# A change to a kernel

A Trainium2 kernel in raw Bass. Each change is traced through the code before it is run; then its result is given, and at the end why.

## The inputs

From the reference program:

~~~python
kernel_name = 'mk_flamingo_gated_d2_seqx_r4_af06a6'
~~~

The reference program's inputs, by name, type and shape:

~~~text
x: float32 [2, 1024, 256]
ctx_2048: float32 [2, 77, 512]
mask_BxS2_if0: int32 [2, 77]
g_xattn: float32 [2]
g_ffn: float32 [2]
L0_xattn_W_in: float32 [256, 256]
L0_xattn_b_in: float32 [256]
L0_xattn_g_res: float32 [256]
L0_xattn_g_init: float32 [512]
L0_ffn_Wr: float32 [256, 8]
L0_ffn_br: float32 [8]
L0_ffn_W1: float32 [8, 256, 1024]
L0_ffn_b1: float32 [8, 1024]
L0_ffn_W2: float32 [8, 1024, 256]
L0_ffn_b2: float32 [8, 256]
L1_xattn_w_qkv: float32 [768, 256]
L1_xattn_w_proj: float32 [256, 256]
L1_xattn_b_proj: float32 [256]
L1_ffn_gate_w: float32 [32, 256]
L1_ffn_w1: float32 [32, 256, 192]
L1_ffn_w3: float32 [32, 256, 192]
L1_ffn_w2: float32 [32, 192, 256]
L1_ffn_e_bias: float32 [32]
~~~

## The kernel

This version passes the check below. Parts that the changes do not touch are left out, as marked.

~~~python
from contextlib import ExitStack, contextmanager
import numpy as np
import concourse.bass as bass
from concourse import mybir
F32 = mybir.dt.float32
BF16 = mybir.dt.bfloat16
F16 = mybir.dt.float16
U32 = mybir.dt.uint32
I32 = mybir.dt.int32
ALU = mybir.AluOpType
ACT = mybir.ActivationFunctionType
AX = mybir.AxisListType
P = 128
B, S, D = 2, 1024, 256
DK = D // P
NTOK = B * S
NTILE = NTOK // P
TPB = S // P
CL, CD = 77, 512
HB = 512
# ... lines 21 to 26 left out
HEADS, HD = 16, D // 16
GH = 4
NGRP = B * HEADS // GH
KEYS = CL + S
MT = 1 + TPB
QB = (0, 0, 1, 1, 0, 2)
KB = (0, 1, 0, 1, 2, 0)
XCH = 4
CNTB, DEPB = 4, 3
QROWS = len(QB) * HD
AROWS = QROWS + 3
# ... lines 38 to 58 left out
YG_AT = XG_AT + XRING * D * 4
# ... lines 60 to 63 left out
class Chain:
    def __init__(self, eng, sem, carrier=None):
        self.eng, self.sem, self.base, self.k, self.it, self.per, self.carrier = eng, sem, 0, 0, None, 0, carrier
# ... lines 67 to 74 left out
    def turns(self, it, per, times):
        self.base, self.k, self.it, self.per = self.base + self.k, 0, it, per
        yield
        assert self.k == per, (self.k, per)
        self.base, self.k, self.it = self.base + per * times, 0, None
# ... lines 80 to 98 left out
def make_env(nc, ctx, a, out):
# ... lines 100 to 107 left out
    e.sem = new_semaphore
# ... lines 109 to 140 left out
    e.ps = ctx.enter_context(nc.psum_tensor("ps", [P, 8, HB], F32))
# ... lines 142 to 145 left out
    e.qp = dram("q_parts", [3, D, NTOK], BF16)
    e.kp = dram("k_parts", [3, D, B, KEYS], BF16)
# ... lines 148 to 189 left out
def prepare(e):
    nc, a, ps = e.nc, e.a, e.ps
    sem = e.sem
# ... lines 193 to 223 left out
    iota_t = e.xg[:].rearrange("p a b -> p (a b)")[0:CL, 0:S]
# ... lines 225 to 236 left out
    with nc.Block() as block:
        @block.sync
        def _(sp):
            def load(dst, src, loaded):
                sp.dma_start(dst, src, allow_slow_non_contiguous=True).then_inc(loaded, 16)
# ... lines 242 to 247 left out
            for c in range(XCH):
                tiles = slice(c * NTILE // XCH, (c + 1) * NTILE // XCH)
# ... lines 250 to 257 left out
        def _(pool):
# ... lines 259 to 265 left out
            g.iota(iota_t, pattern=[[1, S]], base=0, channel_multiplier=0, allow_small_or_imprecise_dtypes=True)
# ... lines 267 to 270 left out
            for k, w in enumerate(decay):
# ... lines 272 to 282 left out
        def _(pe):
            def turns(first, end):
                for n in range(first, end):
                    src, rows = turn[n][0:2]
                    if n >= NTR:
                        pe.wait_ge(tr_done, n - NTR + 1)
                    nc.tensor.transpose(ps[:, TRB + n % NTR, 0:rows], src, e.ident[0:rows, 0:rows]).then_inc(tr_raw, 1)
# ... lines 290 to 299 left out
            for b in range(B):
                pe.wait_ge(begun_ready, b + 1)
                for h in range(S // HB):
                    nc.tensor.matmul(ps[0:CL, CNTB + 2 * b + h, :], counts_bc[:, b, :], begun[:, b, h * HB:(h + 1) * HB], start=True, stop=True)
        @block.scalar
        def _(act):
            def copies(first, end):
                for n in range(first, end):
                    rows, dst, scale = turn[n][1:]
                    act.wait_ge(tr_raw, n + 1)
                    if scale is None:
                        nc.scalar.activation(dst, ps[:, TRB + n % NTR, 0:rows], ACT.Copy).then_inc(tr_done, 1)
                    else:
                        nc.scalar.activation(dst, ps[:, TRB + n % NTR, 0:rows], ACT.Copy, scale=scale).then_inc(tr_done, 1)
# ... lines 314 to 323 left out
        def _(dve):
# ... lines 325 to 339 left out
            ch(v.tensor_scalar(wrap, bidx, 0.0, float(S), ALU.is_lt, ALU.mult))
# ... lines 341 to 344 left out
            ch(v.tensor_reduce(copies, same, AX.X, ALU.add))
# ... lines 346 to 401 left out
def chunk_moments(ch, v, e, c):
    tiles = slice(c * CHUNK, (c + 1) * CHUNK)
# ... lines 404 to 410 left out
def chunk_shift(ch, v, e, c):
    tiles = slice(c * CHUNK, (c + 1) * CHUNK)
# ... lines 413 to 415 left out
def mix_and_score(e):
    nc, ps, sem = e.nc, e.ps, e.sem
    xn_ready, xT_raw, xT_ready = sem("mix_xn_ready"), sem("mix_xT_raw"), sem("mix_xT_ready")
# ... lines 419 to 426 left out
    XB, ZB, MB, LB = 0, 2, 4, 6
# ... lines 428 to 435 left out
    with nc.Block() as block:
# ... lines 437 to 447 left out
        def _(dve):
# ... lines 449 to 451 left out
            for b in range(B):
                ch(v.tensor_scalar(e.plug[0:CL, b * S:(b + 1) * S], ps[0:CL, CNTB + 2 * b:CNTB + 2 * b + 2, :].rearrange("p a b -> p (a b)"), -1.0, 0.0, ALU.add, ALU.max))
# ... lines 454 to 481 left out
        def _(pe):
            for s in range(STEPS_ALL):
                i = s
                if i < NTILE:
                    pe.wait_ge(xn_ready, i + 1)
                    if i >= 2:
                        pe.wait_ge(xT_ready, i - 1)
                    for k in range(DK):
                        last = nc.tensor.transpose(ps[:, XB + i % 2, k * P:(k + 1) * P], xn[:, i % U, k * P:(k + 1) * P], e.ident[:])
                    last.then_inc(xT_raw, 1)
                j = s - LAG
                if 0 <= j < NTILE:
                    pe.wait_ge(xT_ready, j + 1)
# ... lines 495 to 521 left out
        def _(act):
            for s in range(STEPS_ALL):
# ... lines 524 to 529 left out
                if 0 <= j < NTILE:
# ... lines 531 to 533 left out
                    nc.scalar.activation(xT[:, j % 2, :, :].rearrange("p k t -> p (k t)"), ps[:, XB + j % 2, 0:D], ACT.Copy).then_inc(xT_ready, 1)
# ... lines 535 to 552 left out
def route(e, layer):
    nc, ps, sem = e.nc, e.ps, e.sem
# ... lines 555 to 577 left out
    assert layer == 0 or free[0][1] >= E1_SCRATCH
# ... lines 579 to 604 left out
    with nc.Block() as block:
# ... lines 606 to 644 left out
        def _(dve):
# ... lines 646 to 680 left out
            if layer == 0:
                dve.wait_ge(act_out, 1)
                ch(v.tensor_reduce(tot, w, AX.X, ALU.add))
# ... lines 684 to 698 left out
            for k in range(kk):
                ch(v.tensor_tensor(work, chosen[:, k], place, ALU.mult))
                ch(v.tensor_reduce(slot[:, :, k], work, AX.X, ALU.add))
# ... lines 702 to 720 left out
            ch(v.tensor_reduce(first, below, AX.X, ALU.add))
# ... lines 722 to 753 left out
def move_tiles0(e, pool, gathered, tcol_ready, y_ready, y_stored):
# ... lines 755 to 762 left out
    def scatter(j, r):
        if isinstance(j, int) and j < 0:
# ... lines 765 to 767 left out
        if not (isinstance(j, int) and j == 0):
# ... lines 769 to 787 left out
def experts0_to_router1(e):
    nc, ps, sem = e.nc, e.ps, e.sem
    gathered = [sem(f"e0_gathered{r}") for r in range(RING0)]
    x_turned, xT_ready = sem("e0_x_turned"), sem("e0_xT_ready")
# ... lines 792 to 797 left out
    assert ZEROS * (NT0 - 1) == NT1 * D
# ... lines 799 to 803 left out
    XB, HB0, YB = 0, 1, 5
    def at_least(j, n):
        return not isinstance(j, int) or j >= n
# ... lines 807 to 811 left out
    with nc.Block() as block:
# ... lines 813 to 818 left out
        def _(sp):
            def body(j, r, turn, first, last):
# ... lines 821 to 824 left out
                if isinstance(j, int) and j == 0:
# ... lines 826 to 835 left out
        def _(pe):
# ... lines 837 to 839 left out
            def turn_x(j, r, turn):
                pe.wait_ge(gathered[r], turn * 16 + 16)
                for k in range(DK):
                    last = nc.tensor.transpose(ps[:, XB, k * P:(k + 1) * P], e.xg[:, r, k * P:(k + 1) * P], e.ident[:])
                last.then_inc(x_turned, 1)
            def up(j, r, turn):
                pe.wait_ge(w1_in[r % 2], turn * (RING0 // 2 * 16) + (r // 2 + 1) * 16)
                pe.wait_ge(xT_ready, j + 1)
# ... lines 848 to 876 left out
        def _(act):
            def copy_x(j, r):
                act.wait_ge(x_turned, j + 1)
                nc.scalar.activation(xT[:, r % 2].rearrange("p k t -> p (k t)"), ps[:, XB, 0:D], ACT.Copy).then_inc(xT_ready, 1)
# ... lines 881 to 895 left out
        def _(dve):
# ... lines 897 to 904 left out
            def next_column(j, r):
                if not isinstance(j, int) or j + RING0 < NT0:
                    dve.wait_ge(x_turned, j + 1)
                    token_column(e, dve, j + RING0, r, tcol_ready)
            def body(j, r, turn, first, last):
# ... lines 910 to 917 left out
                if not first:
                    out(j - 1, (r - 1) % RING0, turn if r else turn - 1, isinstance(j, int) and j <= RING0)
# ... lines 920 to 928 left out
def experts1(e):
    nc, ps, sem = e.nc, e.ps, e.sem
# ... lines 931 to 933 left out
    x_turned, xT_ready = sem("e1_x_turned"), sem("e1_xT_ready")
# ... lines 935 to 939 left out
    gate_step, summed, added, stored = sem("e1_gate_step"), sem("e1_summed"), sem("e1_added"), sem("e1_stored")
# ... lines 941 to 944 left out
    assert o <= E1_SCRATCH
    XB, GB, UB, YB = 0, 2, 4, 6
# ... lines 947 to 953 left out
    rows = [e.carve(at, [D]) for at in range(YG_AT, LOGITS1_AT - D * 4 + 1, D * 4)]
    rows += [e.carve(at, [D], base=e.scr) for at in range(E1_SCRATCH, NTILE * D * 4, D * 4)]
    rows += [e.xg[:, r, :] for r in range(RING1)]
    rows += [e.carve(LOGITS1_AT + n * D * 4, [D]) for n in range(2)]
    assert len(rows) >= NQ, len(rows)
    def yg(i, k):
        return rows[k * NTILE + i]
    def chunk(j, n):
        return ps[:, GB + j % 2, 0:P] if n == 0 else ps[:, UB + j % 2, (n - 1) * P:n * P]
    with nc.Block() as block:
# ... lines 964 to 1004 left out
        def _(pe):
            def turn_x(j):
                pe.wait_ge(gathered[j % XRING], j // XRING * 16 + 16)
                for k in range(DK):
                    last = nc.tensor.transpose(ps[:, XB + j % 2, k * P:(k + 1) * P], xg[:, j % XRING, k * P:(k + 1) * P], e.ident[:])
                last.then_inc(x_turned, 1)
            def gate_up(j, r):
                pe.wait_ge(w13_in[r], j // RING1 * 32 + 32)
                pe.wait_ge(xT_ready, j + 1)
# ... lines 1014 to 1018 left out
            def down(j):
# ... lines 1020 to 1023 left out
                for k, n in enumerate((IA, IB_PAD)):
# ... lines 1025 to 1046 left out
        def _(act):
            def copy_x(j):
# ... lines 1049 to 1051 left out
                nc.scalar.activation(xT[:, j % 2].rearrange("p k t -> p (k t)"), ps[:, XB + j % 2, 0:D], ACT.Copy).then_inc(xT_ready, 1)
# ... lines 1053 to 1064 left out
            for i in range(NTILE):
                act.wait_ge(added, i + 1)
                act.dma_start(o[:, i, :], e.x[:, i, :]).then_inc(stored, 16)
            act.wait_ge(stored, 16 * NTILE)
        @block.vector
        def _(dve):
# ... lines 1071 to 1085 left out
            for k in range(kk):
                ins = v.tensor_reduce(w[:, :, k], scores[:, k].rearrange("p (i e) -> p i e", e=E1), AX.X, ALU.add)
            ch(ins)
            ch(v.tensor_reduce(tot, w, AX.X, ALU.add))
# ... lines 1090 to 1092 left out
            v.tensor_reduce(latest, ps[0:NQ, YB, 0:P], AX.X, ALU.max).then_inc(need_max, 1)
# ... lines 1094 to 1105 left out
            for j in range(NT1 - 2, NT1 + RING1):
                out(j)
            def add(i, k):
                done = (k * NTILE + i) - NTILE + 1
                if k > 0:
                    dve.wait_ge(summed, done)
                v.scalar_tensor_tensor(e.x[:, i, :], yg(i, k), e.gate[:, i, k:k + 1], e.x[:, i, :], ALU.mult, ALU.add).then_inc(summed if k < kk - 1 else added, 1)
            for k in range(kk):
                for p in range(NTILE // 2):
                    dve.wait_ge(got[k][p], 32)
                    add(2 * p, k)
                    add(2 * p + 1, k)
def attention_buffers(e):
    def place(start, end):
        at = [start]
        def buf(shape, dt=F32):
            got = e.carve(at[0], shape, dt)
            at[0] += int(np.prod(shape)) * (2 if dt in (BF16, F16) else 4)
            assert at[0] <= end, (at[0], end)
            return got
        return buf
    k_at = TOP - GH * (KEYS + 1) * 2
    assert k_at >= e.free0
    q_aug0 = place(e.b2_at, e.wqkv_at)([2, GH, HB], BF16)
    k_aug0 = place(k_at, TOP)([GH, KEYS + 1], BF16)
    v_at = ATT0 + B * MT * D * 4
    e.v_all = place(ATT0, v_at)([B, MT, D])
    buf = place(v_at, e.b2_at)
    e.xn_a = buf([4, D]); e.xT_a = buf([2, DK, HB]); e.parts = [buf([4, 3, HB], BF16), e.carve(0, [4, 3, HB], BF16, base=e.scr)]; e.left = buf([4, HB])
    buf = place(v_at, e.b2_at)
    e.q_aug = [q_aug0, buf([2, GH, HB], BF16)]
    e.k_aug = [k_aug0, buf([GH, KEYS + 1], BF16)]
    prob1 = buf([GH, HB])
    e.v_g = [buf([MT, GH, HD + 1]) for _ in range(2)]
    e.oT = buf([HB])
    buf = place(e.wqkv_at, k_at)
    e.prob = [buf([GH, HB]), prob1]
    e.mx = buf([2 * GH, TPB // 2, 3]).rearrange("p (c h) t k -> p c h t k", c=2); e.row_max = buf([GH, TPB // 2]); e.neg_all = buf([P], BF16); e.rest = buf([GH, TPB // 2]); e.negT = buf([P], BF16)
    e.neg = e.neg_all[:, 0:3 * GH * TPB // 2].rearrange("p (n h t) -> p n h t", n=3, h=GH)
    e.rec = buf([TPB // 2, GH])
    e.sums = buf([TPB // 2, GH, HD + 1])
    e.att = e.carve(0, [NTILE, D], base=e.scr)
def combine_and_project(e, y_ready, y_stored):
    nc, ps, sem, a = e.nc, e.ps, e.sem, e.a
    step, var_ready, std_ready, shift_ready = (sem("qkv_" + n) for n in ("step", "var", "std", "shift"))
    xn_ready, xT_raw, xT_ready, v_raw, v_done = (sem("qkv_" + n) for n in ("xn_ready", "xT_raw", "xT_ready", "v_raw", "v_done"))
    unit_raw, part0, left1, part1, unit_done = (sem("qkv_" + n) for n in ("unit_raw", "part0", "left1", "part1", "unit_done"))
# ... lines 1153 to 1158 stand in the diff
    kp = e.kp.rearrange("c (k p) b t -> k p b c t", p=P)
    SCALE = (float(HD) ** -0.5, 1.0)
    XB, VB, UB = 0, 2, 4
    kk = K0
    got = [sem(f"qkv_got{i}") for i in range(NTILE)]
    summed, added = sem("qkv_summed"), sem("qkv_added")
    yg = e.carve(YG0, [NTILE, kk, D])
    wturn = later_turns(e)
    w_raw, w_done = sem("qkv_w_raw"), sem("qkv_w_done")
    NTR = 4
    def gpsimd(pool):
        def third_parts(c, w):
            for n in range(4):
                pool.wait_ge(part1, (c + 1) * 4 + n + 1)
                nc.gpsimd.tensor_tensor(e.parts[c % 2][:, n, 2, 0:w], e.left[:, n, 0:w], e.parts[c % 2][:, n, 1, 0:w], ALU.subtract).then_inc(unit_done, 1)
        third_parts(-1, CL)
        for c in range(CH):
            third_parts(c, HB)
    def sync(sp):
        sp.wait_ge(y_stored, 16 * NT0)
        y = e.y[0][0:NTOK * kk, :].rearrange("(k i p) d -> p i k d", k=kk, p=P)
        for i in range(NTILE):
            sp.dma_start(yg[:, i, :, :], y[:, i, :, :]).then_inc(got[i], 16)
        for n in range(4):
            sp.wait_ge(unit_done, n + 1)
# ... lines 1184 to 1194 stand in the diff
                pe.wait_ge(w_done, n - NTR + 1)
            nc.tensor.transpose(ps[:, XB + n % NTR, 0:rows], src, e.ident[0:rows, 0:rows]).then_inc(w_raw, 1)
        pe.wait_ge(w_done, len(wturn))
        pe.wait_ge(y_ready, NT0)
        for n in range(4):
            nc.tensor.transpose(ps[:, UB + n, 0:CL], e.ctx[:, n // DK, (n % DK) * P:(n % DK + 1) * P], e.ident[0:CL, 0:CL]).then_inc(unit_raw, 1)
        def turn(c):
            for u in range(U):
                i = c * U + u
                pe.wait_ge(xn_ready, i + 1)
                if i >= 2:
                    pe.wait_ge(xT_ready, i - 1)
# ... lines 1207 to 1216 stand in the diff
                for k in range(DK):
                    last = nc.tensor.matmul(ps[:, VB + i % 2, 0:D], e.xT_a[:, c % 2, k, u * P:(u + 1) * P], e.wqkvT[:, k, 2 * D:3 * D], start=(k == 0), stop=(k == DK - 1))
                last.then_inc(v_raw, 1)
            if c + 1 < CH:
                turn(c + 1)
            for n in range(4):
                pe.wait_ge(left1, c * 4 + n + 1)
# ... lines 1224 to 1229 stand in the diff
            nc.scalar.activation(dst, ps[:, XB + n % NTR, 0:rows], ACT.Copy).then_inc(w_done, 1)
        def root(c):
            act.wait_ge(var_ready, c + 1)
            nc.scalar.activation(e.std[:, c * CHUNK:(c + 1) * CHUNK], e.ve[:, c * CHUNK:(c + 1) * CHUNK], ACT.Sqrt).then_inc(std_ready, 1)
        def norm(c):
            act.wait_ge(shift_ready, c + 1)
            for u in range(U):
                i = c * U + u
                if c > 0:
                    act.wait_ge(xT_raw, i - U + 1)
                nc.scalar.activation(e.xn_a[:, u, :], e.x[:, i, :], ACT.Identity, scale=e.rstd[:, i:i + 1], bias=e.shift[:, i:i + 1]).then_inc(xn_ready, 1)
        def copy(c):
            for u in range(U):
                i = c * U + u
                act.wait_ge(xT_raw, i + 1)
                nc.scalar.activation(e.xT_a[:, c % 2, :, u * P:(u + 1) * P], ps[:, XB + i % 2, 0:D].rearrange("p (k t) -> p k t", k=DK), ACT.Copy).then_inc(xT_ready, 1)
        def first_parts(c, w):
            for n in range(4):
                i = (c + 1) * 4 + n
                act.wait_ge(unit_raw, i + 1)
                if c > 0:
                    act.wait_ge(stored[c % 2][n], (c + 1) // 2 * 16)
                nc.scalar.activation(e.parts[c % 2][:, n, 0, 0:w], ps[:, UB + n, 0:w], ACT.Copy, scale=SCALE[n // DK] if c >= 0 else 1.0).then_inc(part0, 1)
        def second_parts(c, w):
            for n in range(4):
                act.wait_ge(left1, (c + 1) * 4 + n + 1)
                nc.scalar.activation(e.parts[c % 2][:, n, 1, 0:w], e.left[:, n, 0:w], ACT.Copy).then_inc(part1, 1)
        first_parts(-1, CL)
        second_parts(-1, CL)
        for c in range(2):
            root(c)
            norm(c)
            copy(c)
        for c in range(CH):
            first_parts(c, HB)
            if c + 2 < CH:
                root(c + 2)
            second_parts(c, HB)
            if c + 2 < CH:
                norm(c + 2)
                copy(c + 2)
    def vector(dve):
        v = nc.vector
        ch = Chain(dve, step)
        for b in range(B):
            v.tensor_copy(e.v_all[0:CL, b, 0, :], e.ctx[:, b, D:2 * D])
        v.tensor_scalar(e.bproj, e.bproj, e.tg[:, 1:2], None, ALU.mult)
        def combined(c, tiles):
            for i in tiles:
                dve.wait_ge(got[i], 16)
                v.scalar_tensor_tensor(e.x[:, i, :], yg[:, i, 0, :], e.gate[:, i, 0:1], e.x[:, i, :], ALU.mult, ALU.add).then_inc(summed, 1)
            for i in tiles:
                dve.wait_ge(summed, i + 1)
                v.scalar_tensor_tensor(e.x[:, i, :], yg[:, i, 1, :], e.gate[:, i, 1:2], e.x[:, i, :], ALU.mult, ALU.add).then_inc(added, 1)
            for i in tiles:
                dve.wait_ge(added, i + 1)
                ins = v.bn_stats(e.stats[:, i, :], e.x[:, i, :])
            if i % CHUNK == CHUNK - 1:
                ch(ins)
                chunk_moments(ch, v, e, c).then_inc(var_ready, 1)
        def shifts(c):
            dve.wait_ge(std_ready, c + 1)
            chunk_shift(ch, v, e, c).then_inc(shift_ready, 1)
        def left(c, n, w):
            dve.wait_ge(part0, (c + 1) * 4 + n + 1)
            if c >= 0:
# ... lines 1296 to 1304 stand in the diff
            left(-1, n, CL)
        for c in range(2):
            i = c * CHUNK
            combined(c, (i, i + 1))
            combined(c, (i + 2, i + 3))
            shifts(c)
        values(0)
        for c in range(CH):
            i = (c + 2) * CHUNK
# ... lines 1314 to 1326 stand in the diff
                values(c + 1)
    programs = Memory()
    programs.v_done, programs.left1, programs.unit_raw = v_done, left1, unit_raw
    programs.gpsimd, programs.sync, programs.tensor, programs.scalar, programs.vector = gpsimd, sync, tensor, scalar, vector
    return programs
def store_chunk(e, sp, c):
    qp = e.qp.rearrange("c (k p) t -> k p c t", p=P)
    kp = e.kp.rearrange("c (k p) b t -> k p b c t", p=P)
    b, t0 = divmod(c * HB, S)
    for n in range(4):
        sp.wait_ge(e.unit_done, (c + 1) * 4 + n + 1)
        dst = qp[n, :, :, c * HB:(c + 1) * HB] if n < DK else kp[n - DK, :, b, :, CL + t0:CL + t0 + HB]
# ... lines 1339 to 1347 stand in the diff
        sp.dma_start(e.q_aug[u][rows, 0, :, :], qv[cq, gg, :, :, bass.ds(b * S, HB)]).then_inc(e.loaded[u], 16)
# ... lines 1349 to 1358 stand in the diff
LATE, NEXT, AHEAD = 0, 1, 2
HALF_AT, PREV_AT = MT + 1, 1
INVERT = 3
SPREAD = (2, 3, 4, 4, 3, 4, 3, 4, 4, 3, 3, 4, 4, 3, 4, 4, 4, 4)
SPLIT_AT = {LATE: 5, NEXT: 14}
BEFORE = 3 * GH
SPREAD_FIRST = (3, 3, 3, 3, 4, 4) + (4,) * 12
SPLIT_AT_FIRST = {LATE: 6, NEXT: 14}
def attend(e, project):
    nc, ps, sem = e.nc, e.ps, e.sem
# ... lines 1369 to 1375 stand in the diff
    bias_added, pad_set = sem("at_bias_added"), sem("at_pad_set")
# ... lines 1377 to 1382 stand in the diff
        if isinstance(g, int) and g == 0:
            return PROLOGUE
        return g * PER_GROUP + (HT + HT // 2)
    def maxima_before(g):
        if isinstance(g, int) and g == 0:
            return MAXES + BEFORE
        return g * (2 * MAXES) + (MAXES + MAXES // 2)
    def groups(eng, body):
        for g in range(NGRP):
            body(g, g % 2, g == 0, g == NGRP - 1)
    def key_rows(mt):
        return (0, CL) if mt == 0 else (CL + (mt - 1) * P, P)
    def half(which, g, u):
        return (g, u, 1) if which == LATE else (g + 1, 1 - u, which - NEXT)
    def maxima_at(s, first, last):
        spread = SPREAD_FIRST if first else SPREAD
        late = MAXES - BEFORE if first else MAXES // 2
        for pos in range(sum(spread[:s]), sum(spread[:s + 1])):
            which = LATE if pos < late else NEXT if pos < late + MAXES else AHEAD
            if not (last and which != LATE):
                yield pos, which, pos + MAXES - late if which == LATE else pos - late - (which - NEXT) * MAXES
    def split_at(s, first, last):
        return [which for which, at in (SPLIT_AT_FIRST if first else SPLIT_AT).items() if at == s and not (last and which != LATE)]
    def odds_at(s, first, last):
        for which in split_at(s - 1, first, last):
            yield "turn", which, 0
        for pos, which, n in maxima_at(s, first, last):
            if n % (2 * GH) == 2 * GH - 1:
                yield "ctx", which, n // (2 * GH)
        if s == PREV_AT and not first:
            yield "half", 1, 0
        if s == HALF_AT:
            yield "half", 0, 0
    class Odds:
        def __init__(self):
            self.base, self.n = 0, 0
        def at(self, base):
            self.base, self.n = base, 0
        def next(self):
            self.n += 1
            return self.base + (self.n - 1)
    def projections_stored(eng):
        for n in range(2):
            for unit in range(4):
                eng.wait_ge(e.qkv_stored[n][unit], 16 * (NTOK // HB // 2 + n))
    def sync(sp):
        def maxima(g, u, c):
            sp.wait_ge(negT_ready, g * 2 + (1 + c))
            for n in range(3):
                sp.dma_start(e.q_aug[u][QROWS + n:QROWS + n + 1, c].rearrange("o h (t n) -> o (h t) n", n=P),
                             e.negT[n * GH * HT:(n + 1) * GH * HT, :]).then_inc(max_in[c], 16)
        store_chunk(e, sp, NTOK // HB - 1)
        projections_stored(sp)
        maxima(0, 0, 0)
        def body(g, u, first, last):
            if not last:
                if not first:
                    sp.wait_ge(s_raw, g * (GH * STEPS))
                load_group(e, sp, g + 1, 1 - u)
# ... lines 1442 to 1447 left out
    def gpsimd(pool):
# ... lines 1449 to 1451 left out
        pool.wait_ge(e.unit_done, 4 * (NTOK // HB + 1))
        for u in range(2):
            ch(g_.memset(e.v_g[u][:, :, :, HD:HD + 1], 1.0))
        ch(g_.memset(e.neg_all, 0.0))
        def values(g, u):
            b, gg = batch_of(g)
            cols = e.v_all[:, b, :, bass.ds(gg * (GH * HD), GH * HD)]
            g_.tensor_copy(e.v_g[u][0:CL, 0, :, 0:HD], cols[0:CL, 0, :].rearrange("p (h r) -> p h r", h=GH)).then_inc(v_ready, 1)
            for mt in range(1, MT):
                pool.wait_ge(v_ready, g * MT + mt)
                pool.sem_inc(carrier, 1)
                g_.tensor_copy(e.v_g[u][:, mt, :, 0:HD], cols[:, mt, :].rearrange("p (h r) -> p h r", h=GH)).then_inc(v_ready, 1)
# ... lines 1464 to 1466 left out
            ch(g_.tensor_scalar(e.rest, e.row_max, -1.0, None, ALU.mult))
            ch(g_.tensor_scalar(e.neg[:, 0], e.rest, 1.0, None, ALU.mult))
            ch(g_.tensor_tensor(e.rest, e.rest, e.neg[:, 0], ALU.subtract))
            ch(g_.tensor_scalar(e.neg[:, 1], e.rest, 1.0, None, ALU.mult))
            g_.tensor_tensor(e.neg[:, 2], e.rest, e.neg[:, 1], ALU.subtract).then_inc(neg_ready, 1)
        def normalise(b, gg, c, count):
            pool.wait_ge(half_inverted, count)
            pool.sem_inc(carrier, 1)
            for t in range(HT):
                ins = g_.tensor_tensor(e.att[:, b * TPB + (c * HT + t), bass.ds(gg * (GH * HD), GH * HD)].rearrange("p (h r) -> p h r", h=GH),
                                       e.sums[:, t, :, 0:HD], e.rec[:, t, :].unsqueeze(2).broadcast_to([P, GH, HD]), ALU.mult)
                if t < HT - 1:
                    ch(ins)
            ins.then_inc(half_done, 1)
        values(0, 0)
        projections_stored(pool)
        pool.wait_ge(v_ready, MT)
        for u in range(2):
            g_.memset(e.k_aug[u][QROWS:AROWS, :, :], 1.0).then_inc(ones_set, 1)
            pool.wait_ge(ones_set, u + 1)
        negate(0, 0)
        for i in range(NTILE):
            last = g_.tensor_tensor(e.x[:, i, :], e.x[:, i, :], e.bproj, ALU.add)
        last.then_inc(bias_added, 1)
        pool.wait_ge(bias_added, 1)
        g_.memset(e.w2b[IB:IB_PAD, :, 1, :], 0.0).then_inc(pad_set, 1)
        pool.wait_ge(pad_set, 1)
        def body(g, u, first, last):
            if not last:
                if not first:
                    pool.wait_ge(pv_done, g * STEPS)
                    pool.sem_inc(carrier, 1)
                values(g + 1, 1 - u)
            if not first:
                normalise(*batch_of(g - 1), 1, g * 2)
            negate(g, 1)
            normalise(*batch_of(g), 0, g * 2 + 1)
            if not last:
                negate(g + 1, 0)
        groups(pool, body)
        normalise(*batch_of(NGRP - 1), 1, NGRP * 2)
    def tensor(pe):
        odds = Odds()
        def odd():
            n = odds.next()
            if not (isinstance(n, int) and n == 0):
                pe.wait_ge(misc_done, n)
# ... lines 1514 to 1519 stand in the diff
                pe.wait_ge(max_done, before)
            nc.tensor.matmul(ps[:, MAXB + pos % NMAXB, :], e.q_aug[u][0:QROWS, c, h, t * P:(t + 1) * P],
                             e.k_aug[u][0:QROWS, h, CL + k * HB:CL + (k + 1) * HB], start=True, stop=True).then_inc(max_raw, 1)
        def context_max(u, c, t):
            odd()
            for h in range(GH):
                ins = nc.tensor.matmul(ps[:, MB, h * CL:(h + 1) * CL], e.q_aug[u][0:QROWS, c, h, t * P:(t + 1) * P],
                                       e.k_aug[u][0:QROWS, h, 0:CL], start=True, stop=True)
            ins.then_inc(misc_raw, 1)
        def turn_maxima(g, c):
            pe.wait_ge(neg_ready, g * 2 + (1 + c))
            odd()
            nc.tensor.transpose(ps[:, MB, 0:P // 2].bitcast(BF16), e.neg_all, e.identb[:]).then_inc(misc_raw, 1)
        def turn_half(count):
            pe.wait_ge(half_out, count)
            odd()
            for t in range(HT):
                ins = nc.tensor.transpose(ps[:, MB, t * P:(t + 1) * P], e.oT[:, t * P:(t + 1) * P], e.ident[:])
            ins.then_inc(misc_raw, 1)
        def weigh(g, u, s):
            mt = s % MT
            k0, rows = key_rows(mt)
            pe.wait_ge(p_ready, g * (GH * STEPS) + GH * (s + 1))
            if mt == 0 and not (isinstance(g, int) and g == 0 and s == 0):
                pe.wait_ge(half_out, g * 2 + s // MT)
            for h in range(GH):
                ins = nc.tensor.matmul(ps[h * 32:h * 32 + HD + 1, AB, :], e.v_g[u][0:rows, mt, h, :], e.prob[s % 2][0:rows, h, :],
                                       start=(mt == 0), stop=(mt == MT - 1))
            ins.then_inc(pv_done, 1)
        def score(g, u, s, h):
            c, mt = divmod(s, MT)
            k0, rows = key_rows(mt)
            n = s * GH + h
            if not (isinstance(g, int) and g == 0 and n < NSB):
                pe.wait_ge(p_ready, g * (GH * STEPS) + (n - NSB + 1))
            nc.tensor.matmul(ps[0:rows, SB + n % NSB, :], e.k_aug[u][0:AROWS, h, k0:k0 + rows],
                             e.q_aug[u][0:AROWS, c, h, :], start=True, stop=True).then_inc(s_raw, 1)
# ... lines 1557 to 1565 stand in the diff
            if n % (2 * GH) == 2 * GH - 1:
                context_max(0, c, n // (2 * GH))
            if pos == TURN_FIRST:
                turn_maxima(0, 0)
        def body(g, u, first, last):
            odds.at(misc_before(g))
            before = maxima_before(g)
            pe.wait_ge(v_ready, g * MT + MT)
            for s in range(STEPS):
                if s % MT == 0:
                    pe.wait_ge(max_in[s // MT], g * (16 * 3) + 16 * 3)
                todo = list(maxima_at(s, first, last))
                skip = 2 if s == 0 and not first else 0
                def maxima(slot):
                    at = slot - skip
# ... lines 1581 to 1587 stand in the diff
                score(g, u, s, 0)
                for what, which, n in odds_at(s, first, last):
                    if what == "turn":
                        hg, hu, c = half(which, g, u)
                        turn_maxima(hg, c)
                maxima(0)
                score(g, u, s, 1)
                maxima(1)
                if s > 0:
                    weigh(g, u, s - 1)
                elif not first:
                    weigh(g - 1, 1 - u, STEPS - 1)
                score(g, u, s, 2)
                maxima(2)
                score(g, u, s, 3)
                maxima(3)
                for what, which, n in odds_at(s, first, last):
                    if what == "ctx":
                        hg, hu, c = half(which, g, u)
                        context_max(hu, c, n)
                    if what == "half":
                        turn_half(g * 2 + 1 - which)
        pe.wait_ge(ones_set, 2)
        pe.wait_ge(psum_set, 1)
        groups(pe, body)
        weigh(NGRP - 1, (NGRP - 1) % 2, STEPS - 1)
        turn_half(NGRP * 2)
    def scalar(act):
        odds = Odds()
        def out(count):
            act.wait_ge(pv_done, count * MT)
            nc.scalar.activation(e.oT, ps[:, AB, :], ACT.Copy).then_inc(half_out, 1)
        def turned(count):
            act.wait_ge(misc_raw, odds.next() + 1)
            if not (isinstance(count, int) and count == 1):
                act.wait_ge(half_done, count - 1)
            o = ps[:, MB, :].rearrange("p (t h c) -> p t h c", t=HT, h=GH)
            nc.scalar.activation(e.sums, o[:, :, :, 0:HD + 1], ACT.Copy).then_inc(misc_done, 1)
        def body(g, u, first, last):
            odds.at(misc_before(g))
            for s in range(STEPS):
                rows = key_rows(s % MT)[1]
                for h in range(GH):
                    act.wait_ge(s_raw, g * (GH * STEPS) + (s * GH + h + 1))
                    if h == 0 and not (isinstance(g, int) and g == 0 and s < 2):
                        act.wait_ge(pv_done, g * STEPS + (s - 1))
                    nc.scalar.activation(e.prob[s % 2][0:rows, h, :], ps[0:rows, SB + (s * GH + h) % NSB, :], ACT.Exp).then_inc(p_ready, 1)
# ... lines 1635 to 1646 left out
        for what, which, n in odds_at(STEPS - 1, False, True):
            odds.next()
        turned(NGRP * 2)
    def vector(dve):
        v = nc.vector
        odds = Odds()
        dve.wait_ge(project.left1, 4 * (NTOK // HB + 1))
        v.memset(ps[:, AB, :], 0.0).then_inc(psum_set, 1)
        def maximum(c, n, pos, before):
            th, k = divmod(n, 2)
            t, h = divmod(th, GH)
            dve.wait_ge(max_raw, before + (pos + 1))
            v.tensor_reduce(e.mx[:, c, h, t, k:k + 1], ps[:, MAXB + pos % NMAXB, :], AX.X, ALU.max).then_inc(max_done, 1)
        def context_max(c, t):
            dve.wait_ge(misc_raw, odds.next() + 1)
            v.tensor_reduce(e.mx[:, c, :, t, 2], ps[:, MB, 0:GH * CL].rearrange("p (h c) -> p h c", h=GH), AX.X, ALU.max).then_inc(misc_done, 1)
        def row_max(g, c):
            dve.wait_ge(max_done, g * (2 * MAXES) + (c + 1) * MAXES)
            dve.wait_ge(misc_done, odds.base + odds.n)
            if not (isinstance(g, int) and g == 0 and c == 0):
                dve.wait_ge(neg_ready, g * 2 + c)
            v.tensor_reduce(e.row_max, e.mx[:, c], AX.X, ALU.max).then_inc(rows_max, 1)
        def invert(count, use):
            dve.wait_ge(misc_done, use + 1)
            if not (isinstance(count, int) and count == 1):
                dve.wait_ge(half_done, count - 1)
            v.reciprocal(e.rec, e.sums[:, :, :, HD]).then_inc(half_inverted, 1)
        def turned(g, c):
            dve.wait_ge(misc_raw, odds.next() + 1)
            if not (isinstance(g, int) and g == 0 and c == 0):
                dve.wait_ge(max_in[1 - c], g * (16 * 3) + c * (16 * 3))
            v.tensor_copy(e.negT[0:3 * GH * HT, :], ps[0:3 * GH * HT, MB, 0:P // 2].bitcast(BF16)).then_inc(negT_ready, 1)
            v.engine_nop().then_inc(misc_done, 1)
        def body(g, u, first, last):
            odds.at(misc_before(g))
            before = maxima_before(g)
            for s in range(STEPS):
                order = list(odds_at(s, first, last))
                todo = list(maxima_at(s, first, last))
                for which in split_at(s, first, last):
                    hg, _, c = half(which, g, u)
                    row_max(hg, c)
                for what, which, n in odds_at(s - INVERT, first, last):
                    if what == "half":
                        invert(g * 2 + 1 - which, half_use)
                for i, (pos, which, n) in enumerate(todo):
                    if i == 1 or len(todo) == 1:
                        for what, which_, n_ in order:
                            if what == "turn":
                                hg, _, c = half(which_, g, u)
                                turned(hg, c)
                    maximum(half(which, g, u)[2], n, pos, before)
                for what, which, n in order:
                    if what == "turn" and not todo:
                        hg, _, c = half(which, g, u)
                        turned(hg, c)
                    if what == "ctx":
                        context_max(half(which, g, u)[2], n)
# ... lines 1705 to 1712 stand in the diff
            if pos == MAXES - 1:
                row_max(0, 0)
            if pos == TURN_FIRST:
                turned(0, 0)
        groups(dve, body)
        invert(NGRP * 2, odds.next())
    programs = Memory()
    programs.half_done = half_done
    programs.gpsimd, programs.sync, programs.tensor, programs.scalar, programs.vector = gpsimd, sync, tensor, scalar, vector
    return programs
def next_of(g, u):
    return (g + 1 - (1 - u)) // 2
def project_and_score(e, attention):
    nc, ps, sem = e.nc, e.ps, e.sem
    aT_raw, aT_ready, o_raw, x_new = (sem("pj_" + n) for n in ("aT_raw", "aT_ready", "o_raw", "x_new"))
    var_ready, std_ready, shift_ready, step = (sem("pj_" + n) for n in ("var", "std", "shift", "step"))
    zn_ready, zT_raw, zT_ready = sem("pj_zn_ready"), sem("pj_zT_raw"), sem("pj_zT_ready")
    lg_raw, lg_done, zn_stored = sem("pj_lg_raw"), sem("pj_lg_done"), sem("pj_zn_stored")
    LAG, BEHIND = 2, 2 * CHUNK
    STATS_AT = CHUNK - 1 + LAG + 1
    AB, ZB, OB, LB = 0, 2, 4, 6
    aT = e.ysb[:].rearrange("p u (k t) -> p u k t", k=DK)
    zT = e.xg[:].rearrange("p u (k t) -> p u k t", k=DK)
    zn = e.att
    e.logits = e.carve(LOGITS1_AT, [NTILE, E1])
    STEPS_ALL = NTILE + BEHIND + LAG
    def sync(sp):
        for i in range(NTILE):
            sp.wait_ge(zn_ready, i + 1)
            sp.dma_start(e.xn[1][i * P:(i + 1) * P, :], zn[:, i, :]).then_inc(zn_stored, 16)
        sp.wait_ge(zn_stored, 16 * NTILE)
    def tensor(pe):
        pe.wait_ge(attention.half_done, NGRP * 2)
        for s in range(STEPS_ALL):
            i = s
            if i < NTILE:
                if i >= 2:
                    pe.wait_ge(aT_ready, i - 1)
                for k in range(DK):
                    last = nc.tensor.transpose(ps[:, AB + i % 2, k * P:(k + 1) * P], e.att[:, i, k * P:(k + 1) * P], e.ident[:])
                last.then_inc(aT_raw, 1)
            j = s - LAG
            if 0 <= j < NTILE:
                pe.wait_ge(aT_ready, j + 1)
                if j >= 2:
                    pe.wait_ge(x_new, j - 1)
                for k in range(DK):
# ... lines 1760 to 1843 left out
def kernel(**inputs):
# ... lines 1845 to 1849 left out
    out = nc.dram_tensor("out", (B, S, D), F32, kind="ExternalOutput").ap()
    flamingo_block(nc, out, **aps)
    return run_bass_kernel_spmd(nc, [arrays], core_ids=[0]).results[0]["out"]
~~~

## The check

Each version is built for the chip and then run in the instruction-level simulator with its race detector on. The run must end, and the outputs must be finite and agree with the reference within bounds. A version can fail by a data race, a semaphore race, a deadlock, NaN or inf, wrong values, a read of memory that it has not written, or a refusal by the build. The simulator fills memory that was never written with NaN and refuses most reads of bytes that still belong to an earlier tile.

## Change 1, to the kernel above

~~~diff
--- before.py
+++ after.py
@@ -1153,6 +1153,7 @@
     stored = e.qkv_stored = [[sem(f"qkv_stored{n}_{u}") for u in range(4)] for n in range(2)]
     e.loaded = [sem(f"at_loaded{u}") for u in range(2)]
     e.q2_loaded = [sem(f"at_q2_loaded{u}") for u in range(2)]
+    e.first_loaded, e.max_raw, e.max_done = sem("at_first_loaded"), sem("at_max_raw"), sem("at_max_done")
     e.unit_done = unit_done
     U = 4
     CH = NTOK // HB
@@ -1184,11 +1185,10 @@
             sp.dma_start(kp[n % DK, :, n // DK, :, 0:CL], e.parts[1][:, n, :, 0:CL]).then_inc(stored[1][n], 16)
         for c in range(CH - 1):
             store_chunk(e, sp, c)
-            if (c + 1) * HB == S:
-                for n in range(4):
-                    sp.wait_ge(stored[0][n], 16 * (c // 2 + 1))
-                    sp.wait_ge(stored[1][n], 16 * (1 + (c + 1) // 2))
-                load_group(e, sp, 0, 0)
+            if c == 0:
+                load_first_half(e, sp)
+            if c == 1:
+                load_second_half(e, sp)
     def tensor(pe):
         for n, (src, rows, dst) in enumerate(wturn):
             if n >= NTR:
@@ -1207,10 +1207,21 @@
                 for k in range(DK):
                     last = nc.tensor.transpose(ps[:, XB + i % 2, k * P:(k + 1) * P], e.xn_a[:, u, k * P:(k + 1) * P], e.ident[:])
                 last.then_inc(xT_raw, 1)
+        def first_maxima(places):
+            for pos in places:
+                if pos == 0:
+                    pe.wait_ge(xT_ready, NTILE)
+                    pe.wait_ge(e.first_loaded, 16 * 2 * len(QB))
+                if pos >= 2:
+                    pe.wait_ge(e.max_done, pos - 1)
+                t, h = divmod(pos, GH)
+                nc.tensor.matmul(ps[:, XB + pos % 2, :], e.q_aug[0][0:QROWS, 0, h, t * P:(t + 1) * P],
+                                 e.k_aug[0][0:QROWS, h, CL:CL + HB], start=True, stop=True).then_inc(e.max_raw, 1)
         turn(0)
         for c in range(CH):
             for u in range(U):
                 i = c * U + u
+                first_maxima(EARLY_VALUES.get((c, u), ()))
                 pe.wait_ge(xT_ready, i + 1)
                 if i >= 2:
                     pe.wait_ge(v_done, i - 1)
@@ -1224,6 +1235,7 @@
                 for k in range(DK):
                     last = nc.tensor.matmul(ps[:, UB + n, :], e.wqkvT[:, k, n * P:(n + 1) * P], e.xT_a[:, c % 2, k, :], start=(k == 0), stop=(k == DK - 1))
                 last.then_inc(unit_raw, 1)
+                first_maxima(EARLY_UNITS.get((c, n), ()))
     def scalar(act):
         for n, (src, rows, dst) in enumerate(wturn):
             act.wait_ge(w_raw, n + 1)
@@ -1296,9 +1308,15 @@
                 dve.wait_ge(unit_done, c * 4 + n + 1)
             v.scalar_tensor_tensor(e.left[:, n, 0:w], ps[:, UB + n, 0:w], SCALE[n // DK] if c >= 0 else 1.0, e.parts[c % 2][:, n, 0, 0:w],
                                    ALU.mult, ALU.subtract).then_inc(left1, 1)
+        def first_maxima(places):
+            for pos in places:
+                t, h = divmod(pos, GH)
+                dve.wait_ge(e.max_raw, pos + 1)
+                v.tensor_reduce(e.mx[:, 0, h, t, 0:1], ps[:, XB + pos % 2, :], AX.X, ALU.max).then_inc(e.max_done, 1)
         def values(c):
             for u in range(U):
                 i = c * U + u
+                first_maxima(EARLY_VALUES.get((c, u), ()))
                 dve.wait_ge(v_raw, i + 1)
                 v.tensor_copy(e.v_all[:, i // TPB, 1 + i % TPB, :], ps[:, VB + i % 2, 0:D]).then_inc(v_done, 1)
         for n in range(4):
@@ -1314,13 +1332,16 @@
             if c + 2 < CH:
                 combined(c + 2, (i, i + 1))
             left(c, 0, HB)
+            first_maxima(EARLY_UNITS.get((c, 0), ()))
             if c + 2 < CH:
                 combined(c + 2, (i + 2,))
             left(c, 1, HB)
+            first_maxima(EARLY_UNITS.get((c, 1), ()))
             if c + 2 < CH:
                 combined(c + 2, (i + 3,))
-            left(c, 2, HB)
-            left(c, 3, HB)
+            for n in (2, 3):
+                left(c, n, HB)
+                first_maxima(EARLY_UNITS.get((c, n), ()))
             if c + 2 < CH:
                 shifts(c + 2)
             if c + 1 < CH:
@@ -1339,9 +1360,10 @@
         sp.dma_start(dst, e.parts[c % 2][:, n, :, :]).then_inc(e.qkv_stored[c % 2][n], 16)
 def batch_of(g):
     return g // (NGRP // B), g % (NGRP // B)
+def group_sources(e):
+    return (e.qp.rearrange("c (g h r) t -> c g r h t", h=GH, r=HD), e.kp.rearrange("c (g h r) b t -> c g r h b t", h=GH, r=HD))
 def load_group(e, sp, g, u):
-    qv = e.qp.rearrange("c (g h r) t -> c g r h t", h=GH, r=HD)
-    kv = e.kp.rearrange("c (g h r) b t -> c g r h b t", h=GH, r=HD)
+    qv, kv = group_sources(e)
     b, gg = batch_of(g)
     for n, (cq, ck) in enumerate(zip(QB, KB)):
         rows = slice(n * HD, (n + 1) * HD)
@@ -1349,10 +1371,31 @@
         sp.dma_start(e.k_aug[u][rows, :, 0:KEYS], kv[ck, gg, :, :, b, :]).then_inc(e.loaded[u], 16)
     for n, cq in enumerate(QB):
         sp.dma_start(e.q_aug[u][n * HD:(n + 1) * HD, 1, :, :], qv[cq, gg, :, :, bass.ds(b * S + HB, HB)]).then_inc(e.q2_loaded[u], 16)
+def load_first_half(e, sp):
+    qv, kv = group_sources(e)
+    for sem, count in ((e.qkv_stored[1][0], 16), (e.qkv_stored[0][0], 16), (e.qkv_stored[0][DK], 16)):
+        sp.wait_ge(sem, count)
+    for n, (cq, ck) in enumerate(zip(QB, KB)):
+        rows = slice(n * HD, (n + 1) * HD)
+        sp.dma_start(e.q_aug[0][rows, 0, :, :], qv[cq, 0, :, :, 0:HB]).then_inc(e.first_loaded, 16)
+        sp.dma_start(e.k_aug[0][rows, :, 0:CL + HB], kv[ck, 0, :, :, 0, 0:CL + HB]).then_inc(e.first_loaded, 16)
+def load_second_half(e, sp):
+    qv, kv = group_sources(e)
+    for sem in (e.qkv_stored[1][0], e.qkv_stored[1][DK]):
+        sp.wait_ge(sem, 32)
+    for n, ck in enumerate(KB):
+        sp.dma_start(e.k_aug[0][n * HD:(n + 1) * HD, :, CL + HB:KEYS], kv[ck, 0, :, :, 0, CL + HB:KEYS]).then_inc(e.loaded[0], 16)
+    for n, cq in enumerate(QB):
+        sp.dma_start(e.q_aug[0][n * HD:(n + 1) * HD, 1, :, :], qv[cq, 0, :, :, HB:S]).then_inc(e.q2_loaded[0], 16)
+def loads_of(g, u):
+    return (next_of(g, u) + 1) * (2 * 16 * len(QB)) - (0 if u else 16 * len(QB))
 def load_w2(e, eng, ex):
     w = e.a["L1_ffn_w2"][ex:ex + W2_TURN]
     eng.dma_start(e.w2b[0:IA, ex:ex + W2_TURN, 0, :], w[:, 0:IA].rearrange("e p d -> p e d")).then_inc(e.w2_in, 16)
     eng.dma_start(e.w2b[0:IB, ex:ex + W2_TURN, 1, :], w[:, IA:I1].rearrange("e p d -> p e d")).then_inc(e.w2_in, 16)
+EARLY = 16
+EARLY_UNITS = {(2, 0): (0,), (2, 1): (1, 2), (2, 2): (3,), (2, 3): (4, 5), (3, 0): (8, 9), (3, 1): (10, 11), (3, 2): (12, 13), (3, 3): (14, 15)}
+EARLY_VALUES = {(3, 1): (6,), (3, 3): (7,)}
 STEPS = 2 * MT
 HT = TPB // 2
 MAXES = 2 * GH * HT
@@ -1369,7 +1412,8 @@
     loaded, q2_loaded = e.loaded, e.q2_loaded
     max_in = [sem(f"at_max_in{c}") for c in range(2)]
     v_ready, ones_set, psum_set = sem("at_v_ready"), sem("at_ones_set"), sem("at_psum_set")
-    max_raw, max_done, misc_raw, misc_done = (sem("at_" + n) for n in ("max_raw", "max_done", "misc_raw", "misc_done"))
+    max_raw, max_done = e.max_raw, e.max_done
+    misc_raw, misc_done = sem("at_misc_raw"), sem("at_misc_done")
     rows_max, neg_ready, negT_ready = sem("at_rows_max"), sem("at_neg_ready"), sem("at_negT_ready")
     step, carrier = sem("at_step"), sem("at_carrier")
     s_raw, p_ready, pv_done = sem("at_s_raw"), sem("at_p_ready"), sem("at_pv_done")
@@ -1377,6 +1421,8 @@
     half_out, half_inverted, half_done = (sem("at_half_" + n) for n in ("out", "inverted", "done"))
     MAXB, NMAXB, SB, NSB, AB, MB = 0, 3, 3, 3, 6, 7
     PARTS = len(QB)
+    assert EARLY == GH * HT
+    first_order = [(0, 2 * th) for th in range(GH * HT)] + [(0, 2 * th + 1) for th in range(GH * HT)] + [(1, n) for n in range(BEFORE)]
     TURN_FIRST = MAXES + BEFORE // 2 - 1
     PROLOGUE, PER_GROUP = HT + BEFORE // (2 * GH) + 1, TPB + 4
     def misc_before(g):
@@ -1514,6 +1560,8 @@
         def maximum(g, u, c, n, pos, before):
             th, k = divmod(n, 2)
             t, h = divmod(th, GH)
+            if isinstance(g, int) and g == 0 and c == 0 and pos == EARLY:
+                pe.wait_ge(max_done, EARLY)
             if pos >= NMAXB:
                 pe.wait_ge(max_done, before + (pos - NMAXB + 1))
             elif pos == 0 and not (isinstance(before, int) and before == 0):
@@ -1557,9 +1605,9 @@
         odds.at(0)
         pe.wait_ge(project.v_done, NTILE)
         pe.wait_ge(project.left1, 4 * (NTOK // HB + 1))
-        pe.wait_ge(loaded[0], 16 * PARTS * 2)
-        for pos in range(MAXES + BEFORE):
-            c, n = divmod(pos, MAXES)
+        pe.wait_ge(loaded[0], 16 * PARTS)
+        for pos in range(EARLY, MAXES + BEFORE):
+            c, n = first_order[pos]
             if pos == MAXES:
                 pe.wait_ge(q2_loaded[0], 16 * PARTS)
             maximum(0, 0, c, n, pos, 0)
@@ -1581,7 +1629,7 @@
                     for pos, which, n in todo[at:] if slot == GH - 1 else todo[at:at + 1] if at >= 0 else ():
                         hg, hu, c = half(which, g, u)
                         if which == NEXT and n == 0:
-                            pe.wait_ge(loaded[hu], next_of(g, u) * (16 * PARTS * 2) + 16 * PARTS * 2)
+                            pe.wait_ge(loaded[hu], loads_of(g, u))
                         if which == AHEAD and n == 0:
                             pe.wait_ge(q2_loaded[hu], next_of(g, u) * (16 * PARTS) + 16 * PARTS)
                         maximum(hg, hu, c, n, pos, before)
@@ -1705,8 +1753,8 @@
                     if what == "half":
                         half_use = odds.next()
         odds.at(0)
-        for pos in range(MAXES + BEFORE):
-            c, n = divmod(pos, MAXES)
+        for pos in range(EARLY, MAXES + BEFORE):
+            c, n = first_order[pos]
             maximum(c, n, pos, 0)
             if n % (2 * GH) == 2 * GH - 1:
                 context_max(c, n // (2 * GH))
~~~

### Trace

1. The hunks, in order.
- Semaphores `first_loaded`, `max_raw` and `max_done` are created early.
- `sync`: the group-0 load is split into `load_first_half` (after chunk 0) and `load_second_half` (after chunk 1).
- PE and DVE get `first_maxima` (banks XB 0/1, `q_aug[0]`, `k_aug[0]`, `e.mx`), called at the `EARLY_VALUES` and `EARLY_UNITS` places.
- `group_sources` is factored out, and `loads_of(g, u)` is new.
- `attend`: `max_raw` and `max_done` are reused, `first_order` is added, and the prologue starts at pos 16 on PE and DVE.
- The prologue waits `loaded[0]` for 96 instead of 192.
- The body's NEXT wait on `loaded[hu]` uses `loads_of(g, u)`.

2. Does `load_first_half` read DRAM that has been stored? Group 0 covers rows g*64, so 0..63, within the first half of D. Those rows come from unit 0 for q and unit 2 for k. The context store is `kp[n % DK, :, n // DK, :, 0:CL]`, so n=0 is half 0 of batch 0, on `stored[1][0]`. The waits are `(qkv_stored[1][0], 16)`, `(qkv_stored[0][0], 16)` and `(qkv_stored[0][DK], 16)`. No chunk 1 or 2 store is issued before them on SP, so each 16 names one store. Closed.

3. `load_second_half` waits `stored[1][0]` and `stored[1][2]` for 32. Each is the context's 16 plus chunk 1's 16. Chunk 3, the next user, is stored later. It loads k columns 589..1100 and q half 1, disjoint from the first half. Closed.

4. Do the earlier destination writes hit live bytes? `k_aug0` takes 4*1102*2 = 8816 bytes below TOP and `q_aug0` takes 8192 bytes at `b2_at`. The load now precedes `combined(3)`, which reads `yg` at `YG0`. The lines defining `YG0`, TOP and `b2_at` are left out, so an overlap cannot be decided here. `e.mx` starts 8192 bytes after `wqkv_at`, behind `prob[0]`. DVE's first write there comes at c=2, after its last `yg` read in the c=1 trip. `wqkvT` would need 2*768*4 = 6144 bytes, but its own placement is left out.

5. PSUM of the early maxima. pos 0 runs at (2, 0). PE has already issued `turn(3)`, and `wait_ge(xT_ready, NTILE)` makes all 16 copies leave banks 0 and 1. Values use banks 2/3 and units 4..7. pos 2 waits `max_done` 1 before it rewrites bank 0, and pos 15 waits 14. Closed by `if pos >= 2: pe.wait_ge(e.max_done, pos - 1)`.

6. Do PE and DVE take the same order, and can they block? On both, c=2 units give 0; 1, 2; 3; 4, 5. `values(3)` then gives 6 before tile u=1 and 7 before u=3, and c=3 units give 8..15. At (2, 0) PE waits `first_loaded` 192, which is 12 DMAs of 16. SP issues them after the chunk 0 store, which needs only chunk 0 units. `xT_ready` 16 comes from ACT's `copy(3)`, issued in its c=1 trip before `first_parts(2)`. No cycle.

7. Prologue. pos 0..15 map to `divmod(pos, GH)`, that is n = 2*pos and k=0, key half 0. `first_order` starts with the same 16 pairs, then has n = 1, 3, ..., 31, then 12 of c=1. DVE writes `mx[..., 0:1]` early and k=1 later, so all 32 k=0 and k=1 entries of half 0 are written. At pos 16 PE waits `max_done` 16, which frees banks 0 and 1 before three-bank rotation. Context maxima fall at n = 7, 15, 23, 31 on both engines. `row_max(0, 0)` at pos 31 waits `max_done` 32. Closed.

8. Prologue load counts. `first_loaded` 192 was awaited at pos 0. `loaded[0]` receives six k increments from the second half, 96, and the wait is `16 * PARTS` = 96. `q2_loaded[0]` receives 96 as before. Closed.

9. The body's NEXT wait. `half(NEXT, g, u)` returns `(g + 1, 1 - u, 0)`, so `hu = 1 - u`. Only `loaded[0]` lost 96 increments, since group 0 went into slot 0; `loaded[1]` is filled by whole `load_group` calls of 192. Is the subtraction applied for hu=0? The code is `(next_of(g, u) + 1) * (2 * 16 * len(QB)) - (0 if u else 16 * len(QB))`.
- g=0, u=0: `next_of` = (0+1-1)//2 = 0, giving 192-96 = 96, on `loaded[1]`.
- g=1, u=1: `next_of` = 1, giving 384-0 = 384, on `loaded[0]`.
The subtraction is made for the wrong slot.

10. Follow g=0. `late` = 32-12 = 20, and `SPREAD_FIRST` reaches 20 after six steps, so NEXT n=0 is at s=6. PE waits `loaded[1]` for 96, then `maximum` reads `e.q_aug[1][0:QROWS, 0, ...]` and `e.k_aug[1][0:QROWS, ...]`, all 96 rows. SP's `load_group(e, sp, 1, 1)` issues 12 DMAs on `loaded[1]`, q and k for n = 0..5. Even if increments came in issue order, 96 covers only n = 0, 1, 2, rows 0..47. The Trainium skill's DMA page says that DMAs are not ordered by sharing a queue, and that only full counts show data landed.

11. Does another wait order the rest of the load before that matmul? `max_in[0]` at s=0 comes from SP DMAs issued ahead of `load_group`. `max_in[1]` is awaited at s=9, after s=6. `p_ready`, `misc_done` and `max_done` come from engines that do not wait on `loaded[1]` in the printed lines. So rows 48..95 of slot 1 are written by DMAs that nothing orders with PE's read.

12. Follow g=1. `loaded[0]` holds 96 + 192 (group 2) = 288. PE waits for 384. The next increments come from group 4's load in SP's g=3 trip, after `sp.wait_ge(s_raw, g * (GH * STEPS))` = 3*72 = 216. PE, stopped in g=1, cannot supply 216. This hangs on every schedule if execution gets there.

13. For AHEAD, the `q2_loaded[hu]` formula is unchanged and its counts are still 96 per group. No fault there.

14. Weighing: `loads_of` tests the current slot where the target slot is meant. This gives an under-wait in group 0 and an over-wait in group 1. The under-wait is reached first, at s=6 of group 0, and the race detector should report the unordered read of `q_aug[1]`/`k_aug[1]` against the second half of its DMAs. That partial wait might instead be reported as a semaphore race. If neither is flagged, the run deadlocks in group 1. The forecast is a data race, with the deadlock as the sure fallback.

Verdict before the run: it fails with a data race (chance of passing: 2 in 100).

### Result

The version failed with a semaphore race.

~~~text
SemaphoreRace: PE (I-4392) waits for semaphore $142 at_loaded1 >= 96, which can be met by SP (I-2624) (incremented it to 16), SP (I-2625) (incremented it to 32), SP (I-2626) (incremented it to 48), SP (I-2627) (incremented it to 64), SP (I-2628) (incremented it to 80), SP (I-2629) (incremented it to 96) and also by SP (I-2630) (incremented it to 112), SP (I-2631) (incremented it to 128), SP (I-2632) (incremented it to 144), SP (I-2633) (incremented it to 160), SP (I-2634) (incremented it to 176), SP (I-2635) (incremented it to 192): on hardware the wait may pass after either.
~~~

## Trying a fix

Step 9 found it, and step 10 its count: PE waits for `at_loaded1 >= 96`, while SP's twelve DMAs of group 1, I-2624 to I-2635, raise it to 192. `loads_of` must deduct 96 when the target `1 - u` is slot 0, so when `u` is 1.

~~~diff
--- before.py
+++ after.py
@@ -1389,5 +1389,5 @@
         sp.dma_start(e.q_aug[0][n * HD:(n + 1) * HD, 1, :, :], qv[cq, 0, :, :, HB:S]).then_inc(e.q2_loaded[0], 16)
 def loads_of(g, u):
-    return (next_of(g, u) + 1) * (2 * 16 * len(QB)) - (0 if u else 16 * len(QB))
+    return (next_of(g, u) + 1) * (2 * 16 * len(QB)) - (16 * len(QB) if u else 0)
 def load_w2(e, eng, ex):
     w = e.a["L1_ffn_w2"][ex:ex + W2_TURN]
~~~

Group 0 now waits for 192 on `loaded[1]`, the whole of its load. Group 1 waits for 96 + 192 = 288 on `loaded[0]`, and later groups add 192 per use, so neither the partial wait nor the deadlock of step 12 remains. The prologue's 96 is already right. The remaining risk is placement: the earlier loads may meet live bytes of `yg`, whose address is left out. A pass is likely. Chance of passing: 88 in 100.

The patched version passed the check.

The run confirms that the two totals, 192 on `loaded[1]` and 288 on `loaded[0]`, pass the check, and that the earlier loads raised no fault over placement there; the patched version was not run on a chip. The patch cures the fault: each wait asks for exactly what its slot has received. It gives up no part of the change, and the early maxima and both half loads stay. The printed lines show no other place to mend.

## Why change 1 failed

The deciding rule, from the DMA page of the Trainium skill, is that DMAs in flight on one semaphore fill each other's count, so only the full total shows that the data landed. Before the change every group came by a whole `load_group`, and the wait asked for that full total in either slot. A chip would be harmed: `maximum` reads all 96 rows of `q_aug[1]` and `k_aug[1]` while some may still be arriving.

The trace in hindsight. Step 14 went wrong in its ranking. It said "the race detector should report the unordered read" and put the partial wait behind that as an alternative. It assumed, without checking, that the memory conflict would be named before the ambiguous count. Step 10 already held what decides the class: a wait for half of what twelve DMAs add, with nothing ordering them. A wait that different increments can meet is named as a semaphore race, and it comes before the matmul whose read is unordered.

Steps 9 to 11 hold.

Step 12's second fault, the wait for 384 with 288 on `loaded[0]` at g=1, is a real deadlock by the arithmetic. It was never seen in a run, since the semaphore race was reported instead.

Step 4 left placement open for want of the omitted lines. The pass of the patched version shows no conflict there in the check.

To carry over. When part of a load moves to another semaphore, recompute each wait's total for the slot the wait names, not for the loop's current slot. An increment that a `wait_ge` does not count is safe when it is ordered after the wait or after the increments that the wait counts. Where it is ordered after neither and can meet the wait in place of a counted one, as among these twelve DMAs, the wait is itself a semaphore race, here met before the read it guards.
